# A change to a kernel

A Trainium2 kernel in raw Bass. Each change is traced through the code before it is run; then its result is given, and at the end why.

## The inputs

From the reference program:

~~~python
kernel_name = 'mk_prb_d1_jaxref_r8_bf320b'
_drawn_inputs = setup_inputs
def setup_inputs(seed: int=0):
    np.random.seed(seed)
    _w = jnp.asarray
    def _L0_attn_setup():
        import jax, jax.numpy as jnp
        import numpy as np
        B, S, D, H = (2, 256, 256, 16)
        HD = D // H
        NEG = jnp.float32(-1000000000.0)
        key = jax.random.key(seed)
        ks = jax.random.split(key, 6)
        slopes = np.array([2 ** (-8.0 * (i + 1) / H) for i in range(H)], dtype=np.float32)
        return {'hidden_states': jax.random.normal(ks[0], (B, S, D), jnp.float32), 'qkv_w': jax.random.normal(ks[1], (3 * D, D), jnp.float32) * (1.0 / np.sqrt(D)), 'qkv_b': jax.random.normal(ks[2], (3 * D,), jnp.float32) * 0.01, 'out_w': jax.random.normal(ks[3], (D, D), jnp.float32) * (1.0 / np.sqrt(D)), 'out_b': jax.random.normal(ks[4], (D,), jnp.float32) * 0.01, 'alibi_slopes': jnp.asarray(slopes)}
    _L0_attn_in = _L0_attn_setup()
    def _L0_ffn_setup():
        import jax, jax.numpy as jnp
        import numpy as np
        B, S, H = (1, 128, 256)
        F = 128
        E = 16
        K = 2
        NS = 1
        ROUTE_SCALE = 1.0
        key = jax.random.key(seed)
        ks = jax.random.split(key, 8)
        def w(k, shape, fan_in):
            return jax.random.normal(k, shape, jnp.float32) * fan_in ** (-0.5)
        return {'hidden_states': jax.random.normal(ks[0], (B, S, H), jnp.float32), 'gate_w': w(ks[1], (H, E), H), 'expert_bias': jnp.zeros((E,), jnp.float32), 'shared_gate_w': w(ks[2], (H, F * NS), H), 'shared_up_w': w(ks[3], (H, F * NS), H), 'shared_down_w': w(ks[4], (F * NS, H), F * NS), 'experts_gate_up': w(ks[5], (E, H, 2 * F), H), 'experts_down': w(ks[6], (E, F, H), F)}
    _L0_ffn_in = _L0_ffn_setup()
    _d = {'L0_attn_hidden_states': _L0_attn_in['hidden_states'], 'L0_attn_qkv_w': _L0_attn_in['qkv_w'], 'L0_attn_qkv_b': _L0_attn_in['qkv_b'], 'L0_attn_out_w': _L0_attn_in['out_w'], 'L0_attn_out_b': _L0_attn_in['out_b'], 'L0_attn_alibi_slopes': _L0_attn_in['alibi_slopes'], 'L0_ffn_gate_w': _L0_ffn_in['gate_w'], 'L0_ffn_expert_bias': _L0_ffn_in['expert_bias'], 'L0_ffn_shared_gate_w': _L0_ffn_in['shared_gate_w'], 'L0_ffn_shared_up_w': _L0_ffn_in['shared_up_w'], 'L0_ffn_shared_down_w': _L0_ffn_in['shared_down_w'], 'L0_ffn_experts_gate_up': _L0_ffn_in['experts_gate_up'], 'L0_ffn_experts_down': _L0_ffn_in['experts_down']}
    _x0 = _d['L0_attn_hidden_states']
    _d['L0_attn_hidden_states'] = jax.random.normal(jax.random.fold_in(jax.random.key(seed), 1), (2, 1024, 256), dtype=_x0.dtype)
    del _x0
    return _d
def setup_inputs(seed=0):
    import zlib
    import numpy as np
    out = dict(_drawn_inputs(seed))
    spreads = {'L0_ffn_expert_bias': (0.0, 0.1)}
    factors = {'L0_attn_qkv_b': 5.958, 'L0_attn_out_b': 7.617}
    for name, (base, spread) in spreads.items():
        noise = np.random.default_rng([zlib.crc32(name.encode()), seed]).standard_normal(out[name].shape)
        drawn = base * np.exp(spread * noise) if base else spread * noise
        out[name] = jnp.asarray(drawn.astype(out[name].dtype))
    for name, factor in factors.items():
        out[name] = (out[name] * factor).astype(out[name].dtype)
    return out
~~~

## The kernel

This version passes the check below. Parts that the changes do not touch are left out, as marked.

~~~python
from contextlib import ExitStack
import numpy as np
import concourse.bass as bass
import concourse.mybir as mybir
F32 = mybir.dt.float32
F32R = mybir.dt.float32r
BF16 = mybir.dt.bfloat16
I32 = mybir.dt.int32
ALU = mybir.AluOpType
ACT = mybir.ActivationFunctionType
AX = mybir.AxisListType
P = 128
B, S, D, H = 2, 1024, 256, 16
HD = D // H
T = B * S
TT = T // P
KC = D // P
E, F, K_TOP = 16, 128, 2
# ... lines 19 to 21 left out
HG = 4
NG = B * H // HG
QT = S // P
CH = 512
# ... lines 26 to 33 left out
K_EXP = N0 + 3
N_AUX = K_EXP - AUX0
AUXP = H // 2 * N_AUX
STEPS = [(qc, kb) for qc in range(2) for kb in range(4 * qc + 4)]
NS = len(STEPS)
def max_pieces():
    out = [(0, 0, 4), (1, 0, 2), (1, 2, 2)]
    for qt in range(2, QT):
        out += [(qt, j, 1) for j in range(HG)]
# ... lines 43 to 48 stand in the diff
    exp_cost = [CH - max(0, STEPS[s][1] * P - STEPS[s][0] * CH) + 230 for _, s, _ in items]
    pieces = []
    for (ahead, ps), (start, end) in WINDOWS:
        cost = [(1 + PIECES[p][0]) * P * PIECES[p][2] + 200 if p < NP - 1 else 100 for p in ps]
        pieces += [(start + (end - start) * sum(cost[:n]) / sum(cost), ahead, p) for n, p in enumerate(ps)]
    pieces.sort()
    out, now = [], 0
# ... lines 56 to 68 left out
def constants():
# ... lines 70 to 84 left out
    coef[N_ALIBI:, 1, 3] = 1
    e = np.arange(E)
    row = np.concatenate([E - e, (e[None, :] < e[:, None]).ravel(), np.tile(P * e, E), np.repeat(np.arange(NT), E)])
# ... lines 88 to 96 stand in the diff
        "c_sel": sel,
# ... lines 98 to 104 stand in the diff
            return ctx.enter_context(nc.sbuf_tensor(name, shape, dt))
        def sem(name):
            return ctx.enter_context(nc.semaphore(name))
        x_sb = sb("x_sb", [P, TT, D])
        wo_t = sb("wo_t", [P, H // HG, D])
        ident = sb("ident", [P, P])
        cbf = sb("cbf", [P, 5 * P], BF16)
        sel = sb("sel", [P, P])
# ... lines 113 to 121 left out
        mv_pad = sb("mv_pad", [P, 4])
        vg = sb("vg", [P, 2, QT, HG, 32])
        ps = ctx.enter_context(nc.psum_tensor("ps", [P, 8 * CH], F32))
        with nc.sbuf_tensor("xh", [P, KC, T], F32R) as xh, nc.sbuf_tensor("xl", [P, KC, T], F32R) as xl:
            pass
        with nc.sbuf_tensor("rden_x", [P, NG * QT, HG, 32], F32) as rden_x:
            pass
        qs = sb("qs", [P, 2, HG, S], BF16)
        ks = sb("ks", [P, 2, HG, S], BF16)
        with ExitStack() as early:
# ... lines 132 to 137 stand in the diff
            gw = tmp("gw", [P, KC, E])
            gwh = tmp("gwh", [P, KC, E], F32R)
            gwl = tmp("gwl", [P, KC, E], F32R)
            ws = tmp("ws", [P, KC, 2, F])
# ... lines 142 to 149 stand in the diff
            eps_t = tmp("eps_t", [P, 1])
            stats = tmp("stats", [P, TT, 6])
            mv = tmp("mv", [P, TT, 2])
            std = tmp("std", [P, TT])
            rstd = tmp("rstd", [P, TT])
            coef_t = tmp("coef_t", [AUXP, 8])
# ... lines 156 to 158 left out
            cq = tmp("cq", [AUXP, 2, 2])
# ... lines 160 to 166 left out
            etab = tmp("etab", [P, NT * E])
            slot_f = tmp("slot_f", [P, K_TOP, TT])
            eid_f = tmp("eid_f", [P, NT])
# ... lines 170 to 181 stand in the diff
                def now(name, shape, dt=F32):
                    return first.enter_context(nc.sbuf_tensor(name, shape, dt))
                w_nat = now("w_nat", [P, 6, D])
                wo_nat = now("wo_nat", [P, KC, H // HG, HG, 32])
                pos_t = now("pos_t", [AUXP, 2 * S], BF16)
                aux = now("aux", [AUXP, 4, S], BF16)
# ... lines 188 to 195 stand in the diff
            return ps[0:m, n * CH:n * CH + w]
# ... lines 197 to 203 stand in the diff
        s_x = [sem(f"x_loaded{i}") for i in range(4)]
        s_w = sem("w_loaded")
        s_c = sem("consts_loaded")
        s_wo = sem("wo_loaded")
        s_ws = sem("small_weights_loaded")
        s_wgu = sem("expert_gate_up_loaded")
        s_wdn = sem("expert_down_loaded")
        s_zero = sem("zeroed")
        s_clear = sem("slots_cleared")
        s_pool = sem("pool_step")
        s_ln = sem("ln_step")
        s_std = sem("std_ready")
        s_qkb = sem("qk_bias_ready")
        s_small = sem("small_weights_high")
        s_smalll = sem("small_weights_low")
        s_xn = sem("xn_ready")
        s_job = sem("job_ready")
        s_hi = sem("hi_ready")
# ... lines 222 to 228 stand in the diff
        s_r = sem("router_step")
        s_picked = sem("picked_ready")
        s_rank = sem("ranks_ready")
# ... lines 232 to 244 left out
        s_tstep = sem("tile_step")
# ... lines 246 to 254 left out
        s_ld = [[[sem(f"{side}_half{half}_loaded{p}") for p in range(2)] for half in range(2)] for side in "qk"]
# ... lines 256 to 269 left out
        s_dv = sem("divided")
        s_pr = sem("projected")
        s_add = sem("added")
# ... lines 273 to 279 stand in the diff
        X0, R0, V0 = at["x"], at["r"], at["v"]
        QKJ = [n for n, j in enumerate(JOBS) if j[0] == "qk"]
        NJ, NQK = len(JOBS), len(QKJ)
        HI_OF = [sum(j[0] in ("w", "x", "qk") for j in JOBS[:n + 1]) for n in range(NJ)]
# ... lines 284 to 290 stand in the diff
        def _(sp):
            sp.dma_start(w_nat[:, :, :], qkv_w.rearrange("(c p) k -> p c k", p=P)).then_inc(s_w, DMA)
            xv = x.rearrange("b (t p) d -> p (b t) d", p=P)
# ... lines 294 to 327 stand in the diff
            def store_tile(k, u):
                sp.wait_ge(s_yo, k + 1)
# ... lines 330 to 338 stand in the diff
                cols = slice(half * CH, (half + 1) * CH)
# ... lines 340 to 349 stand in the diff
                             auxd[side, bass.ds(g, 1), :, 0:rows, cols].rearrange("g j r s -> r (g j) s")
                             ).then_inc(done, DMA)
            def store_neg(g, par):
                sp.wait_ge(s_n, g + 1)
# ... lines 354 to 360 left out
            with sp.Fori(0, NT // 4 - 1) as i:
                for u in range(4):
                    sp.wait_ge(s_tx, i * 4 + u + 1)
# ... lines 364 to 368 left out
            def group(g, par, ahead):
                if ahead >= 2:
                    sp.wait_ge(s_st, g * (HG * NS) + HG * 4)
                    load(0, g + 2, par, 0)
                    sp.wait_ge(s_st, g * (HG * NS) + HG * 8)
# ... lines 374 to 376 left out
                if ahead >= 2:
                    sp.wait_ge(s_st, g * (HG * NS) + HG * NS)
# ... lines 379 to 385 left out
            for t in range(TT):
                sp.wait_ge(s_add, t + 1)
                sp.dma_start(yv[:, t, :], x_sb[:, t, :]).then_inc(s_y, DMA)
            sp.wait_ge(s_y, DMA * TT)
        @block.gpsimd
        def _(pool):
            g_ = nc.gpsimd
            step = [0]
            def link(ins):
                ins.then_inc(s_pool, 1)
                step[0] += 1
                pool.wait_ge(s_pool, step[0])
            g_.memset(y_out[:, :, :], 0.0).then_inc(s_zero, 1)
            g_.memset(wo_nat[:, :, :, :, :], 0.0).then_inc(s_zero, 1)
            g_.memset(eps_t[:, :], LN_EPS).then_inc(s_zero, 1)
            g_.memset(mv_pad[:, 0:1], 0.0).then_inc(s_pv, PV_CREDIT)
# ... lines 402 to 407 stand in the diff
            link(g_.tensor_copy(sl[:, 1, :], slr[:, 1, :]))
            link(g_.tensor_tensor(slr[:, 2, :], slr[:, 1, :], sl[:, 1, :], ALU.subtract))
            link(g_.tensor_copy(sl[:, 2, :], slr[:, 2, :]))
            for side in range(2):
                c = coef_t[:, 4 * side:4 * side + 4]
# ... lines 413 to 426 left out
            pool.wait_ge(s_free, NJ)
# ... lines 428 to 442 left out
            for n in range(K_TOP * TT):
# ... lines 444 to 456 left out
                g_.tensor_tensor(x_sb[:, t, :], x_sb[:, t, :], yg[:, n % 4, :], ALU.add).then_inc(s_gad, 1)
            copy_next(0, 1)
            with pool.Fori(1, NG // 2 - 1) as i:
                for par in range(2):
                    copy_next(i, par)
# ... lines 462 to 494 stand in the diff
                if kind in ("w", "x", "qk", "r"):
                    act.wait_ge(s_job, n + 1)
                if kind == "w":
                    sc.activation(wh[:, a, b * D:(b + 1) * D], src[:, 0:D], ACT.Copy,
                                  scale=SC if b == 0 else 1.0).then_inc(s_hi, 1)
                elif kind == "x":
                    dst = xh[:, :, 2 * a * P:(2 * a + 2) * P].rearrange("p c (t n) -> p t c n", n=P)
                    sc.activation(dst, src.rearrange("p (t c n) -> p t c n", t=2, c=KC), ACT.Copy).then_inc(s_hi, 1)
                elif kind == "r":
                    sc.activation(prob[:, :, :], src[:, 0:TT * E].rearrange("p (t e) -> p t e", e=E), ACT.Exp,
# ... lines 505 to 536 stand in the diff
                    act.wait_ge(s_h, c - 1)
                sc.activation(th[:, c % 2, :], bank(2 * c), ACT.Tanh, scale=0.5).then_inc(s_th, 1)
            def evacuate_x(k, v):
                act.wait_ge(s_tx, k + 1)
                sc.activation(xt[:, v, :, :], bank(v, KC * P).rearrange("p (c n) -> p c n", c=KC), ACT.Copy
                              ).then_inc(s_xt, 1)
            def tile_tanh(k, v):
                act.wait_ge(s_gu, k + 1)
                sc.activation(te_h[:, v, :], bank(2 + v, F), ACT.Tanh, scale=0.5).then_inc(s_tt, 1)
            def tile_step(k, u, left):
# ... lines 547 to 562 stand in the diff
            def exps(g, s, par):
                qc, kb = STEPS[s]
                lo = max(0, kb * P - qc * CH)
                for j in range(HG):
                    n = HG * s + j
                    act.wait_ge(s_st, g * (HG * NS) + n + 1)
                    if j == 0:
                        act.wait_ge(s_pv, g * NS + s + 1)
                    sc.activation(pt[:, s % 2, j, lo:CH], bank(n % 3)[:, lo:CH], ACT.Exp).then_inc(s_exp, 1)
            def evacuate(g, qc):
                act.wait_ge(s_pv, PV_CREDIT + g * NS + (4 if qc == 0 else NS))
                sc.activation(ot[:, bass.ds(g, 1), qc * CH:(qc + 1) * CH].rearrange("p g s -> p (g s)"),
                              bank(OUT_BANK), ACT.Copy).then_inc(s_ev, 1)
# ... lines 576 to 593 left out
        def _(dve):
            v = nc.vector
            v.memset(mx[:, :, :], 0.0).then_inc(s_mxf, MX_CREDIT)
            for t in range(TT):
                if t % 4 == 0:
                    dve.wait_ge(s_x[t // 4], DMA)
                v.bn_stats(stats[:, t, :], x_sb[:, t, :]).then_inc(s_ln, 1)
# ... lines 601 to 611 stand in the diff
                src = bank(n % 8)
                if kind == "w":
                    dve.wait_ge(s_hi, HI_OF[n])
                    v.scalar_tensor_tensor(wl[:, a, b * D:(b + 1) * D], src[:, 0:D], SC if b == 0 else 1.0,
                                           wh[:, a, b * D:(b + 1) * D], ALU.mult, ALU.subtract).then_inc(s_free, 1)
# ... lines 617 to 622 stand in the diff
                    v.tensor_tensor(xl[:, :, cols].rearrange("p c (t n) -> p t c n", n=P),
                                    src.rearrange("p (t c n) -> p t c n", t=2, c=KC),
                                    xh[:, :, cols].rearrange("p c (t n) -> p t c n", n=P),
                                    ALU.subtract).then_inc(s_free, 1)
                elif kind == "r":
                    route()
                elif kind == "k":
                    place()
# ... lines 631 to 642 stand in the diff
                    b_, kb = t // QT, t % QT
                    dst = v_sb[:, 4 * b_:4 * b_ + 4, kb:kb + 2, :].rearrange("p g t n -> p t g n")
                    v.tensor_tensor(dst, src.rearrange("p (t g n) -> p t g n", t=2, g=4),
                                    vb[:, :].rearrange("p (o g n) -> p o g n", o=1, g=4).to_broadcast([P, 2, 4, HG * HD]),
                                    ALU.add).then_inc(s_free, 1)
            steps = [0]
            def then(ins):
                ins.then_inc(s_r, 1)
# ... lines 651 to 660 left out
            def route():
# ... lines 662 to 682 left out
                v.memset(mv_pad[:, 3:4], 0.0).then_inc(s_free, 1)
            def place():
# ... lines 685 to 700 left out
                then(v.tensor_tensor(et, cnt[:, 2, :].unsqueeze(1).broadcast_to([P, NT, E]), tile_no, ALU.is_le))
                then(v.reduce_sum(eid_f[:, :], et, axis=AX.X))
# ... lines 703 to 718 stand in the diff
                v.scalar_tensor_tensor(th[:, c % 2, :], th[:, c % 2, :], 1.0, bank(2 * c), ALU.add, ALU.mult
                                       ).then_inc(s_ta, 1)
# ... lines 721 to 729 left out
            def tile_hidden(k, w):
                dve.wait_ge(s_tt, k + 1)
                v.scalar_tensor_tensor(te_h[:, w, :], te_h[:, w, :], 1.0, bank(2 + w, F), ALU.add, ALU.mult
                                       ).then_inc(s_tstep, 1)
                dve.wait_ge(s_tstep, k + 1)
# ... lines 735 to 747 stand in the diff
                for u in range(4):
                    tile_step(i * 4 + u, u, 4, i * DMA)
            for u in range(4):
                tile_step(NT - 4 + u, u, 4 - u, (NT // 4 - 1) * DMA)
            def maxima(g, par, p):
# ... lines 753 to 756 left out
                src = ps[:, (4 + 2 * (p % 2)) * CH:(4 + 2 * (p % 2)) * CH + nj * w].rearrange("p (j w) -> p j w", j=nj)
                dst = mx[:, par, :].rearrange("p (j t) -> p j t", j=HG)[:, j0:j0 + nj, qt]
                last = v.reduce_max(dst, src, axis=AX.X)
                last.then_inc(s_mxf, 1)
            def negate(g, par):
                dve.wait_ge(s_mxr, (g + 1) * NP)
                src = bank(6, P, HG * QT)
                v.tensor_scalar(nr[:, par, 0, :], src, -1.0, None, ALU.mult).then_inc(s_nstep, 1)
                dve.wait_ge(s_nstep, g * 2 + 1)
                v.scalar_tensor_tensor(nrf[:, par, :], src, -1.0, nr[:, par, 0, :], ALU.mult,
                                       ALU.subtract).then_inc(s_mxf, 1)
# ... lines 768 to 770 left out
                v.tensor_tensor(nr[:, par, 2, :], nrf[:, par, :], nr[:, par, 1, :], ALU.subtract).then_inc(s_n, 1)
# ... lines 772 to 790 left out
            v.reciprocal(rden[:, :, :], bank(4, NG * QT * HG).rearrange("p (n j) -> p n j", j=HG)).then_inc(s_rden, 1)
            dve.wait_ge(s_gad, K_TOP * TT)
            for b in range(B):
                for n in range(NG * b, NG * (b + 1)):
# ... lines 795 to 797 left out
                    v.tensor_tensor(o, o, bank(n % 4), ALU.mult).then_inc(s_dv, 1)
                for t in range(b * QT, (b + 1) * QT):
                    dve.wait_ge(s_pr, t + 1)
                    v.tensor_tensor(x_sb[:, t, :], x_sb[:, t, :], bank(4 + t % 4, D), ALU.add).then_inc(s_add, 1)
        @block.tensor
        def _(pe):
            te = nc.tensor
            def split_product(out, sides, first=True, last=True):
                ops = [(l, r) for (ah, al, bh, bl) in sides for l, r in ((al, bh), (ah, bl), (ah, bh))]
# ... lines 807 to 813 stand in the diff
                    pe.wait_ge(s_free, n - 7)
# ... lines 815 to 826 stand in the diff
                        ins = te.transpose(out[:, k * P:(k + 1) * P],
                                           xn[:, 2 * a + k // 2, k % 2 * P:(k % 2 + 1) * P], ident[:, :])
                elif kind == "r":
                    pe.wait_ge(s_free, R0)
                    pe.wait_ge(s_smalll, 2)
                    for t in range(TT):
                        ts = slice(t * P, (t + 1) * P)
                        ops = [(l, r) for c in range(KC)
                               for l, r in ((xl[:, c, ts], gwl[:, c, :]), (xl[:, c, ts], gwh[:, c, :]),
                                            (xh[:, c, ts], gwl[:, c, :]), (xh[:, c, ts], gwh[:, c, :]))]
# ... lines 837 to 842 stand in the diff
                                  start=t == 0, stop=t == TT - 1)
                    te.matmul(out[:, 0:TT * E], cbf[:, 3 * P:4 * P], picked[:, :, :].rearrange("p t e -> p (t e)"),
                              start=True, stop=False)
                    for t in range(TT - 1):
                        ins = te.matmul(out[:, (t + 1) * E:TT * E], cbf[:, 4 * P:5 * P],
                                        picked[:, t, :].unsqueeze(1).broadcast_to([P, TT - 1 - t, E]),
                                        start=False, stop=t == TT - 2)
                elif kind == "qk":
                    f, t = slice(a * P, (a + 1) * P), slice(b * CH, (b + 1) * CH)
                    ins = split_product(out, [(wh[:, c, f], wl[:, c, f], xh[:, c, t], xl[:, c, t]) for c in range(KC)])
                else:
                    w = slice(2 * D, 3 * D)
                    for k in range(2):
                        t = slice((2 * a + k) * P, (2 * a + k + 1) * P)
                        ins = split_product(out[:, k * D:(k + 1) * D],
                                            [(xh[:, c, t], xl[:, c, t], wh[:, c, w], wl[:, c, w]) for c in range(KC)])
                ins.then_inc(s_job, 1)
            def shared_down(c):
                pe.wait_ge(s_h, c + 1)
                for t in range(4):
                    ins = te.matmul(ps[:, 2 * c * CH + t * D:2 * c * CH + (t + 1) * D],
                                    hsh[:, c % 2, t * P:(t + 1) * P], wsd[:, :], start=True, stop=True)
                    if t % 2:
                        ins.then_inc(s_sh, 1)
            pe.wait_ge(s_free, NJ)
            for c in range(4):
                t = slice(c * CH, (c + 1) * CH)
                for k in range(2):
                    ins = split_product(bank(2 * c + k), [(wsh[:, m, k, :], wsl[:, m, k, :], xh[:, m, t], xl[:, m, t])
                                                          for m in range(KC)])
                ins.then_inc(s_g1, 1)
# ... lines 874 to 876 left out
            def tile_in(k, u, need):
                pe.wait_ge(s_xin[u], need)
                for c in range(KC):
                    ins = te.transpose(ps[:, (u % 2) * CH + c * P:(u % 2) * CH + (c + 1) * P],
                                       x_in[:, u, c * P:(c + 1) * P], ident[:, :])
                ins.then_inc(s_tx, 1)
            def expert_of(k):
                return pe.value_load(eid[0:1, bass.ds(k, 1)], min_val=0, max_val=E - 1)
            def gate_up(k, w):
                e = expert_of(k)
                pe.wait_ge(s_xt, k + 1)
                for c in range(KC):
                    ins = te.matmul(bank(2 + w, 2 * F), xt[:, w, c, :],
                                    w_gu[:, bass.ds(e, 1), c, :].rearrange("p o f -> p (o f)"),
                                    start=c == 0, stop=c == KC - 1)
                ins.then_inc(s_gu, 1)
            def tile_step(k, u, left, need):
# ... lines 894 to 916 stand in the diff
            def max_scores(g, par, p):
                pe.wait_ge(s_mxf, g * NP + p + 1)
                base = (4 + 2 * (p % 2)) * CH
                if p == NP - 1:
                    pe.wait_ge(s_mxf, MX_CREDIT + g * NP + NP - 1)
                    te.transpose(bank(6, P, HG * QT), mx[:, par, :], ident[:, :]).then_inc(s_mxr, 1)
# ... lines 923 to 925 left out
                for j in range(j0, j0 + nj):
# ... lines 927 to 931 left out
                    ins = te.matmul(ps[:, at + w - P:at + w], idb, mask_q, start=False, stop=True)
                ins.then_inc(s_mxr, 1)
            def exp_scores(g, s, par, heads):
# ... lines 935 to 937 left out
                for j in heads:
                    n = HG * s + j
                    pe.wait_ge(s_exp, g * (HG * NS) + n + 1)
                    out = bank(n % 3)
                    ins = te.matmul(out[:, lo:CH], ks[0:K_EXP, par, j, kb * P:(kb + 1) * P],
                                    qs[0:K_EXP, par, j, qc * CH + lo:(qc + 1) * CH], start=True, stop=not diag)
                    if diag:
                        ins = te.matmul(out[:, lo:lo + P], idb, mask_k, start=False, stop=True)
                    ins.then_inc(s_st, 1)
            def weigh(g, s, par):
                qc, kb = STEPS[s]
                lo = max(0, kb * P - qc * CH)
                pe.wait_ge(s_exp, EXP_CREDIT + g * (HG * NS) + HG * (s + 1))
                if kb == 0:
                    pe.wait_ge(s_ev, g * 2 + qc + 1)
                for j in range(HG):
                    ins = te.matmul(ps[32 * j:32 * j + 32, OUT_BANK * CH + lo:(OUT_BANK + 1) * CH], vg[:, par, kb, j, :],
                                    pt[:, s % 2, j, lo:CH], start=kb == 0, stop=kb == 4 * qc + 3,
                                    tile_position=(0, 32 * j))
                ins.then_inc(s_pv, 1)
            def pair(g, last, count):
                for par in range(2):
                    pe.wait_ge(s_nl[par], count * (3 * DMA))
                    pe.wait_ge(s_vg, g + par + 1)
                    for kind, a, b in [(*x, 0)[:3] for x in ORDER]:
# ... lines 963 to 966 left out
                        elif kind == "max" and not (last and a + par > 1):
                            q = (par + a) % 2
                            if b in (0, FIRST_HALF):
                                for side in range(2):
                                    pe.wait_ge(s_ld[side][int(b > 0)][q], (count + (par + a) // 2) * (LOADS * DMA))
# ... lines 972 to 1023 left out
~~~

## The check

Each version is built for the chip and then run in the instruction-level simulator with its race detector on. The run must end, and the outputs must be finite and agree with the reference within bounds. A version can fail by a data race, a semaphore race, a deadlock, NaN or inf, wrong values, a read of memory that it has not written, or a refusal by the build. The simulator fills memory that was never written with NaN and refuses most reads of bytes that still belong to an earlier tile.

## Change 1, to the kernel above

~~~diff
--- before.py
+++ after.py
@@ -43,6 +43,7 @@
     return out
 PIECES = max_pieces()
 NP = len(PIECES) + 1
+RING = 4
 EARLY = 7
 def schedule():
     items = [("exp", s, j) for s in range(NS) for j in range(HG)]
@@ -88,9 +89,12 @@
     sel = np.zeros((P, P), np.float32)
     for m in range(P):
         sel[m // 32 * 32 + HD, m] = 1
+    perm = np.zeros((P, P), np.float32)
+    perm[k, k // (P // 2) * (P // 2) + k % HD * HG + k // HD % HG] = 1
     lower = (k[:, None] < k[None, :]).astype(np.float32)
     return {
         "c_ident": np.eye(P, dtype=np.float32),
+        "c_perm": perm,
         "c_bf": np.concatenate([np.eye(P), above, above.T, lower, np.ones((P, P))], 1).astype(bf),
         "c_pos": np.tile(np.concatenate([tq, tk], 1), (H // 2, 1)).astype(bf),
         "c_coef": np.tile(coef.reshape(N_AUX, 8), (H // 2, 1)),
@@ -98,7 +102,7 @@
         "c_row": row.astype(np.float32),
     }
 def build(nc, x, qkv_w, qkv_b, out_w, out_b, slopes, gate_w, ebias, sg_w, su_w, sd_w, e_gu, e_dn,
-          c_ident, c_bf, c_pos, c_coef, c_sel, c_row, y):
+          c_ident, c_perm, c_bf, c_pos, c_coef, c_sel, c_row, y):
     ctx = ExitStack()
     with ctx:
         def sb(name, shape, dt=F32):
@@ -132,6 +136,9 @@
             def tmp(name, shape, dt=F32):
                 return early.enter_context(nc.sbuf_tensor(name, shape, dt))
             xn = tmp("xn", [P, TT, D])
+            with ExitStack() as first:
+                parts = first.enter_context(nc.sbuf_tensor("parts", [P, RING, 3, CH], BF16))
+                part_r = first.enter_context(nc.sbuf_tensor("part_r", [P, RING, CH], F32))
             w_gu = tmp("w_gu", [P, E, KC, 2 * F])
             wh = tmp("wh", [P, KC, 3 * D], F32R)
             wl = tmp("wl", [P, KC, 3 * D], F32R)
@@ -142,8 +149,10 @@
             wsh = tmp("wsh", [P, KC, 2, F], F32R)
             wsl = tmp("wsl", [P, KC, 2, F], F32R)
             wsd = tmp("wsd", [P, D])
+            perm = tmp("perm", [P, P])
             qkb = tmp("qkb", [P, 4])
-            qkb_in = tmp("qkb_in", [P, 4])
+            qkb_in = tmp("qkb_in", [4, P])
+            qkb_row = tmp("qkb_row", [4, P])
             vb = tmp("vb", [P, D])
             eb = tmp("eb", [P, E])
             row = tmp("row", [P, E + 2 * E * E + NT * E])
@@ -170,12 +179,8 @@
             y_out = tmp("y_out", [P, 4, D])
             ht = tmp("ht", [P, 2, P])
             with ExitStack() as first:
-                def now(name, shape, dt=F32):
-                    return first.enter_context(nc.sbuf_tensor(name, shape, dt))
-                part_h = now("part_h", [P, 2, CH], BF16)
-                part_m = now("part_m", [P, 2, CH], BF16)
-                part_l = now("part_l", [P, 2, CH], BF16)
-                part_r = now("part_r", [P, 2, CH])
+                te_h = first.enter_context(nc.sbuf_tensor("te_h", [P, 2, F], F32))
+                hh = first.enter_context(nc.sbuf_tensor("hh", [P, 2, F], F32))
             th = tmp("th", [P, 2, CH])
             hsh = tmp("hsh", [P, 2, CH])
             with ExitStack() as first:
@@ -188,8 +193,6 @@
             w_dn = tmp("w_dn", [P, E, D])
             x_in = tmp("x_in", [P, 4, D])
             xt = tmp("xt", [P, 2, KC, P])
-            te_h = tmp("te_h", [P, 2, F])
-            hh = tmp("hh", [P, 2, F])
         pt = sb("pt", [P, 2, HG, CH])
         ot = sb("ot", [P, NG, S])
         def bank(n, w=CH, m=P):
@@ -197,7 +200,7 @@
         idb = cbf[:, 0:P]
         mask_q = cbf[:, P:2 * P]
         mask_k = cbf[:, 2 * P:3 * P]
-        qkd = nc.dram_tensor("qk_parts", [2, NG, 3, HD, HG, S], BF16, kind="Internal").ap()
+        qkd = nc.dram_tensor("qk_parts", [2, 3, NG, HD, HG, S], BF16, kind="Internal").ap()
         auxd = nc.dram_tensor("aux_rows", [2, NG, HG, N_AUX, S], BF16, kind="Internal").ap()
         xsd = nc.dram_tensor("sorted_tokens", [SLOTS, D], F32, kind="Internal").ap()
         ysd = nc.dram_tensor("sorted_outputs", [SLOTS, D], F32, kind="Internal").ap()
@@ -222,7 +225,9 @@
         s_free = sem("bank_freed")
         s_res = sem("residual_ready")
         s_mid = sem("mid_ready")
-        s_parts = [[sem(f"part{k}_stored{i}") for i in range(2)] for k in range(3)]
+        s_parts = [sem(f"parts_stored{i}") for i in range(RING)]
+        s_bias = sem("bias_permuted")
+        s_id = sem("ident_loaded")
         s_aux = sem("aux_ready")
         s_auxst = sem("aux_stored")
         s_prob = sem("router_exp_ready")
@@ -273,7 +278,7 @@
         s_y = sem("y_stored")
         block = ctx.enter_context(nc.Block())
         JOBS = ([("w", kc, c) for kc in range(KC) for c in range(3)] + [("o", oc, 0) for oc in range(2)]
-                + [("x", n, 0) for n in range(TT // 2)] + [("r", 0, 0)]
+                + [("b", 0, 0)] + [("x", n, 0) for n in range(TT // 2)] + [("r", 0, 0)]
                 + [("qk", fc, tc) for tc in range(2) for fc in range(4)] + [("k", 0, 0)]
                 + [("qk", fc, tc) for tc in range(2, 4) for fc in range(4)] + [("v", n, 0) for n in range(TT // 2)])
         at = {kind: next(n for n, j in enumerate(JOBS) if j[0] == kind) for kind in ("x", "r", "v")}
@@ -284,7 +289,7 @@
         OUT_BANK = 3
         EXP_CREDIT, PV_CREDIT, MX_CREDIT = 3, 2, 2
         DMA = 16
-        N_CONST = 11
+        N_CONST = 10
         LOADS = 4
         SC = HD ** -0.5
         @block.sync
@@ -294,34 +299,32 @@
             for n in range(4):
                 sp.dma_start(x_sb[:, 4 * n:4 * n + 4, :], xv[:, 4 * n:4 * n + 4, :]).then_inc(s_x[n], DMA)
             sp.wait_ge(s_zero, 3)
+            sp.wait_ge(s_c, DMA * N_CONST)
+            sp.wait_ge(s_wo, 3 * DMA)
+            sp.wait_ge(s_ws, 4 * DMA)
             xz = xsd.rearrange("(p k) d -> p (k d)", p=P)
             for n in range(NT // 4):
                 sp.dma_start(xz[:, n * 4 * D:(n + 1) * 4 * D], y_out[:, :, :].rearrange("p k d -> p (k d)")
                              ).then_inc(s_clear, DMA)
-            sp.dma_start(w_gu[:, :, :, :], e_gu.rearrange("e (c p) f -> p e c f", p=P)).then_inc(s_wgu, DMA)
             for n in range(4):
                 side, half = n // 2, n % 2
                 sp.wait_ge(s_aux, n + 1)
                 for b in range(B):
                     sp.dma_start(auxd[side, b * 4 + 2 * half:b * 4 + 2 * half + 2].rearrange("g j r s -> (g j r) s"),
                                  aux[:, n, :]).then_inc(s_auxst, DMA)
-            for i in range(NQK):
-                _, fc, tc = JOBS[QKJ[i]]
-                side, half = fc // 2, fc % 2
-                b, s0 = tc // 2, tc % 2 * CH
-                for part, buf in enumerate((part_h, part_m, part_l)):
-                    if part == 0:
-                        sp.wait_ge(s_hi, HI_OF[QKJ[i]])
-                    else:
-                        sp.wait_ge((s_mid, s_free)[part - 1], (i, QKJ[i])[part - 1] + 1)
-                    g0 = b * 4 + 2 * half
-                    for g in range(2):
-                        dst = qkd[side, g0 + g, part, :, :, s0:s0 + CH].rearrange("d j s -> j d s")
-                        sp.dma_start(dst, buf[g * P // 2:(g + 1) * P // 2, i % 2, :]
-                                     ).then_inc(s_parts[part][i % 2], DMA)
             sp.wait_ge(s_job, X0)
             sp.wait_ge(s_auxst, 4 * B * DMA)
             sp.dma_start(w_dn[:, :, :], e_dn.rearrange("e f d -> f e d")).then_inc(s_wdn, DMA)
+            for i in range(NQK):
+                _, fc, tc = JOBS[QKJ[i]]
+                side, g0 = fc // 2, tc // 2 * 4 + fc % 2 * 2
+                cols = slice(tc % 2 * CH, (tc % 2 + 1) * CH)
+                sp.wait_ge(s_free, QKJ[i] + 1)
+                sp.dma_start(qkd[side, :, g0:g0 + 2, :, :, cols].rearrange("n g d j s -> (g d j) n s"),
+                             parts[:, i % RING, :, :]).then_inc(s_parts[i % RING], DMA)
+            for stored in s_parts:
+                sp.wait_ge(stored, DMA * NQK // RING)
+            sp.dma_start(w_gu[:, :, :, :], e_gu.rearrange("e (c p) f -> p e c f", p=P)).then_inc(s_wgu, DMA)
             sp.wait_ge(s_scat, K_TOP * TT * DMA)
             def load_tile(k, u):
                 sp.dma_start(x_in[:, u, :], xsd[bass.ds(k * P, P), :]).then_inc(s_xin[u], DMA)
@@ -330,9 +333,6 @@
                 sp.dma_start(ysd[bass.ds(k * P, P), :], y_out[:, u, :]).then_inc(s_ys[u], DMA)
             for k in range(4):
                 load_tile(k, k)
-            for stored in s_parts:
-                for i in range(2):
-                    sp.wait_ge(stored[i], DMA * NQK)
             sp.wait_ge(s_sh, TT // 2)
             def load(side, g, par, half):
                 dst, order, done = (qs, ks)[side], (Q_PARTS, K_PARTS)[side], s_ld[side][half][par]
@@ -340,10 +340,10 @@
                 for t0, n in ((0, 3), (3, 2), (5, 1)):
                     p0 = order[t0]
                     if side == 0:
-                        src = qkd[0, bass.ds(g, 1), p0:p0 + 1, :, :, cols].rearrange("g n d j s -> (g n) d j s")
+                        src = qkd[0, p0:p0 + 1, bass.ds(g, 1), :, :, cols].rearrange("n g d j s -> (g n) d j s")
                         src = src.broadcast_to([n, HD, HG, CH])
                     else:
-                        src = qkd[1, bass.ds(g, 1), 0:n, :, :, cols].rearrange("g n d j s -> (g n d) j s")
+                        src = qkd[1, 0:n, bass.ds(g, 1), :, :, cols].rearrange("n g d j s -> (g n) d j s")
                     sp.dma_start(dst[HD * t0:HD * (t0 + n), par, :, cols], src).then_inc(done, DMA)
                 rows = (N_ALIBI, N_AUX)[side]
                 sp.dma_start(dst[AUX0:AUX0 + rows, par, :, cols],
@@ -402,6 +402,8 @@
             g_.memset(mv_pad[:, 1:2], 0.0).then_inc(s_ev, 1)
             link(g_.memset(vg[:, :, :, :, :], 0.0))
             link(g_.memset(vg[:, :, :, :, HD:HD + 1], 1.0))
+            g_.tensor_copy(qkb_row[:, :].rearrange("p (g d j) -> p g j d", j=HG, d=HD),
+                           qkb_in[:, :].rearrange("p (g j d) -> p g j d", j=HG, d=HD)).then_inc(s_bias, 1)
             pool.wait_ge(s_c, DMA * N_CONST)
             link(g_.tensor_copy(sl[:, 0, :], slope_in[:, :]))
             link(g_.tensor_tensor(slr[:, 1, :], slope_in[:, :], sl[:, 0, :], ALU.subtract))
@@ -462,33 +464,28 @@
         @block.scalar
         def _(act):
             sc = nc.scalar
-            for dst, src in ((ident, c_ident), (cbf, c_bf), (pos_t, c_pos), (coef_t, c_coef), (sel, c_sel)):
+            act.dma_start(ident[:, :], c_ident).then_inc(s_id, DMA)
+            act.dma_start(perm[:, :], c_perm).then_inc(s_id, DMA)
+            for dst, src in ((cbf, c_bf), (pos_t, c_pos), (coef_t, c_coef), (sel, c_sel)):
                 act.dma_start(dst[:, :], src).then_inc(s_c, DMA)
             for half in range(2):
                 heads = slopes[half * H // 2:(half + 1) * H // 2].rearrange("(h o) -> h o", o=1)
                 act.dma_start(slope_in[:, half:half + 1], heads.unsqueeze(1).broadcast_to([H // 2, N_AUX, 1])
                               ).then_inc(s_c, DMA)
-            act.dma_start(qkb_in[:, :], qkv_b[0:2 * D].rearrange("(c p) -> p c", p=P),
-                          allow_slow_non_contiguous=True).then_inc(s_c, DMA)
+            act.dma_start(qkb_in[:, :], qkv_b[0:2 * D].rearrange("(c p) -> c p", p=P)).then_inc(s_c, DMA)
             act.dma_start(vb[:, :], qkv_b[2 * D:3 * D].partition_broadcast(P)).then_inc(s_c, DMA)
             act.dma_start(row[:, :], c_row.partition_broadcast(P)).then_inc(s_c, DMA)
             act.dma_start(eb[:, :], ebias.partition_broadcast(P)).then_inc(s_c, DMA)
             act.wait_ge(s_zero, 2)
             for oc in range(KC):
-                for hg in range(H // HG):
-                    act.dma_start(wo_nat[:, oc, hg, :, 0:HD],
-                                  out_w[oc * P:(oc + 1) * P, hg * HG * HD:(hg + 1) * HG * HD].rearrange(
-                                      "p (j d) -> p j d", d=HD)).then_inc(s_wo, DMA)
+                act.dma_start(wo_nat[:, oc, :, :, 0:HD].rearrange("p g j d -> p (g j) d"),
+                              out_w[oc * P:(oc + 1) * P, :].rearrange("p (h d) -> p h d", d=HD)).then_inc(s_wo, DMA)
             act.dma_start(wo_nat[:, :, 0, 0, HD:HD + 1].rearrange("p c o -> p (c o)"),
                           out_b.rearrange("(c p) -> p c", p=P), allow_slow_non_contiguous=True).then_inc(s_wo, DMA)
             act.dma_start(gw[:, :, :], gate_w.rearrange("(c p) e -> p c e", p=P)).then_inc(s_ws, DMA)
             act.dma_start(ws[:, :, 0, :], sg_w.rearrange("(c p) f -> p c f", p=P)).then_inc(s_ws, DMA)
             act.dma_start(ws[:, :, 1, :], su_w.rearrange("(c p) f -> p c f", p=P)).then_inc(s_ws, DMA)
             act.dma_start(wsd[:, :], sd_w).then_inc(s_ws, DMA)
-            act.wait_ge(s_c, DMA * N_CONST)
-            sc.activation(qkb[:, 0:2], qkb_in[:, 0:2], ACT.Copy, scale=SC).then_inc(s_qkb, 1)
-            sc.activation(qkb[:, 2:4], qkb_in[:, 2:4], ACT.Copy).then_inc(s_qkb, 1)
-            act.wait_ge(s_qkb, 2)
             def high(n):
                 kind, a, b = JOBS[n]
                 src = bank(n % 8)
@@ -505,32 +502,29 @@
                                   scale=-1.0).then_inc(s_prob, 1)
                 elif kind == "qk":
                     i = QKJ.index(n)
-                    if i >= 2:
-                        act.wait_ge(s_parts[0][i % 2], 2 * DMA * (i // 2))
-                        act.wait_ge(s_res, i - 1)
-                    sc.activation(part_h[:, i % 2, :], src, ACT.Identity, bias=qkb[:, a:a + 1]).then_inc(s_hi, 1)
+                    if i == 0:
+                        act.wait_ge(s_qkb, 2)
+                    if i >= RING:
+                        act.wait_ge(s_parts[i % RING], DMA * (i // RING))
+                    sc.activation(parts[:, i % RING, 0, :], src, ACT.Identity, bias=qkb[:, a:a + 1]).then_inc(s_hi, 1)
                     if i:
                         middle(i - 1)
             def middle(i):
                 act.wait_ge(s_res, i + 1)
-                if i >= 2:
-                    act.wait_ge(s_parts[1][i % 2], 2 * DMA * (i // 2))
-                    act.wait_ge(s_free, QKJ[i - 2] + 1)
-                sc.activation(part_m[:, i % 2, :], part_r[:, i % 2, :], ACT.Copy).then_inc(s_mid, 1)
+                sc.activation(parts[:, i % RING, 1, :], part_r[:, i % RING, :], ACT.Copy).then_inc(s_mid, 1)
             for n in range(X0):
+                high(n)
+            act.wait_ge(s_ln, 2 * TT)
+            act.wait_ge(s_zero, 3)
+            sc.activation(std[:, :], mv[:, :, 1], ACT.Sqrt, bias=eps_t[:, :]).then_inc(s_std, 1)
+            for n in range(X0, R0):
                 high(n)
             act.wait_ge(s_ws, 4 * DMA)
             sc.activation(gwh[:, :, :], gw[:, :, :], ACT.Copy).then_inc(s_small, 1)
             sc.activation(wsh[:, :, :, :], ws[:, :, :, :], ACT.Copy).then_inc(s_small, 1)
-            act.wait_ge(s_ln, 2 * TT)
-            act.wait_ge(s_zero, 3)
-            sc.activation(std[:, :], mv[:, :, 1], ACT.Sqrt, bias=eps_t[:, :]).then_inc(s_std, 1)
-            for n in range(X0, NJ):
+            for n in range(R0, NJ):
                 high(n)
             middle(NQK - 1)
-            for stored in s_parts:
-                for i in range(2):
-                    act.wait_ge(stored[i], DMA * NQK)
             for c in range(4):
                 act.wait_ge(s_g1, c + 1)
                 if c >= 2:
@@ -547,16 +541,18 @@
                 v = u % 2
                 act.wait_ge(s_tht, k + 1)
                 sc.activation(ht[:, v, :], bank(4 + v, P), ACT.Copy).then_inc(s_ht, 1)
-                if left > 1:
-                    tile_tanh(k + 1, 1 - v)
                 if left > 2:
-                    evacuate_x(k + 2, v)
-            evacuate_x(0, 0)
-            evacuate_x(1, 1)
-            tile_tanh(0, 0)
+                    tile_tanh(k + 2, v)
+                if left > 3:
+                    evacuate_x(k + 3, 1 - v)
+            for k in range(2):
+                evacuate_x(k, k)
+            for k in range(2):
+                tile_tanh(k, k)
+            evacuate_x(2, 0)
             with act.Fori(0, NT // 4 - 1) as i:
                 for u in range(4):
-                    tile_step(i * 4 + u, u, 4)
+                    tile_step(i * 4 + u, u, 4 + 3)
             for u in range(4):
                 tile_step(NT - 4 + u, u, 4 - u)
             sc.activation(std[:, 0:1], std[:, 1:2], ACT.Exp).then_inc(s_exp, EXP_CREDIT)
@@ -601,11 +597,6 @@
             for t in range(TT):
                 dve.wait_ge(s_ln, t + 1)
                 v.bn_aggr(mv[:, t, :], stats[:, t, :]).then_inc(s_ln, 1)
-            dve.wait_ge(s_pool, 2 + 5 + 10)
-            for n in range(4):
-                side, half = n // 2, n % 2
-                v.tensor_scalar(aux[:, n, :], pos_t[:, side * S:(side + 1) * S], cq[:, side, half:half + 1], None,
-                                ALU.mult).then_inc(s_aux, 1)
             def low(n):
                 kind, a, b = JOBS[n]
                 dve.wait_ge(s_job, n + 1)
@@ -617,6 +608,11 @@
                 elif kind == "o":
                     v.tensor_copy(wo_t[:, :, a * P:(a + 1) * P],
                                   src.rearrange("p (g n) -> p g n", n=P)).then_inc(s_free, 1)
+                elif kind == "b":
+                    v.tensor_scalar(qkb[:, 0:2], src[:, 0:2], SC, None, ALU.mult).then_inc(s_qkb, 1)
+                    v.tensor_copy(qkb[:, 2:4], src[:, 2:4]).then_inc(s_qkb, 1)
+                    dve.wait_ge(s_qkb, 2)
+                    v.memset(mv_pad[:, 2:3], 0.0).then_inc(s_free, 1)
                 elif kind == "x":
                     dve.wait_ge(s_hi, HI_OF[n])
                     cols = slice(2 * a * P, (2 * a + 2) * P)
@@ -631,12 +627,10 @@
                 elif kind == "qk":
                     i = QKJ.index(n)
                     dve.wait_ge(s_hi, HI_OF[n])
-                    v.scalar_tensor_tensor(part_r[:, i % 2, :], src, qkb[:, a:a + 1], part_h[:, i % 2, :],
+                    v.scalar_tensor_tensor(part_r[:, i % RING, :], src, qkb[:, a:a + 1], parts[:, i % RING, 0, :],
                                            ALU.add, ALU.subtract).then_inc(s_res, 1)
                     dve.wait_ge(s_mid, i + 1)
-                    if i >= 2:
-                        dve.wait_ge(s_parts[2][i % 2], 2 * DMA * (i // 2))
-                    v.tensor_tensor(part_l[:, i % 2, :], part_r[:, i % 2, :], part_m[:, i % 2, :],
+                    v.tensor_tensor(parts[:, i % RING, 2, :], part_r[:, i % RING, :], parts[:, i % RING, 1, :],
                                     ALU.subtract).then_inc(s_free, 1)
                 else:
                     t = 2 * a
@@ -703,16 +697,23 @@
                 v.tensor_scalar(eid[:, :], eid_f[:, :], float(E - 1), None, ALU.min).then_inc(s_free, 1)
             for n in range(X0):
                 low(n)
-            dve.wait_ge(s_small, 2)
-            v.tensor_tensor(gwl[:, :, :], gw[:, :, :], gwh[:, :, :], ALU.subtract).then_inc(s_smalll, 1)
-            v.tensor_tensor(wsl[:, :, :, :], ws[:, :, :, :], wsh[:, :, :, :], ALU.subtract).then_inc(s_smalll, 1)
             dve.wait_ge(s_std, 1)
             v.reciprocal(rstd[:, :], std[:, :]).then_inc(s_ln, 1)
             dve.wait_ge(s_ln, 2 * TT + 1)
             for t in range(TT):
                 v.tensor_scalar(xn[:, t, :], x_sb[:, t, :], mv[:, t, 0:1], rstd[:, t:t + 1],
                                 ALU.subtract, ALU.mult).then_inc(s_xn, 1)
-            for n in range(X0, NJ):
+            for n in range(X0, R0):
+                low(n)
+            dve.wait_ge(s_small, 2)
+            v.tensor_tensor(gwl[:, :, :], gw[:, :, :], gwh[:, :, :], ALU.subtract).then_inc(s_smalll, 1)
+            v.tensor_tensor(wsl[:, :, :, :], ws[:, :, :, :], wsh[:, :, :, :], ALU.subtract).then_inc(s_smalll, 1)
+            dve.wait_ge(s_pool, 2 + 5 + 10)
+            for n in range(4):
+                side, half = n // 2, n % 2
+                v.tensor_scalar(aux[:, n, :], pos_t[:, side * S:(side + 1) * S], cq[:, side, half:half + 1], None,
+                                ALU.mult).then_inc(s_aux, 1)
+            for n in range(R0, NJ):
                 low(n)
             for c in range(4):
                 dve.wait_ge(s_th, c + 1)
@@ -735,13 +736,14 @@
                 v.scalar_tensor_tensor(hh[:, w, :], te_h[:, w, :], 0.5, ps[:, (2 + w) * CH + F:(2 + w) * CH + 2 * F],
                                        ALU.mult, ALU.mult).then_inc(s_hh, 1)
             def tile_step(k, u, left, stored):
-                if left > 1:
-                    tile_hidden(k + 1, (u + 1) % 2)
                 dve.wait_ge(s_dn, k + 1)
                 if stored is not None:
                     dve.wait_ge(s_ys[u], stored)
                 v.tensor_copy(y_out[:, u, :], bank(6 + u % 2, D)).then_inc(s_yo, 1)
-            tile_hidden(0, 0)
+                if left > 2:
+                    tile_hidden(k + 2, u % 2)
+            for k in range(2):
+                tile_hidden(k, k)
             for u in range(4):
                 tile_step(u, u, 4, None)
             with dve.Fori(1, NT // 4 - 1) as i:
@@ -807,7 +809,7 @@
                 for k, (l, r) in enumerate(ops):
                     ins = te.matmul(out, l, r, start=k == 0, stop=k == len(ops) - 1)
                 return ins
-            pe.wait_ge(s_c, DMA * N_CONST)
+            pe.wait_ge(s_id, 2 * DMA)
             for n, (kind, a, b) in enumerate(JOBS):
                 out = bank(n % 8)
                 if n >= 8:
@@ -815,12 +817,16 @@
                 if kind == "w":
                     pe.wait_ge(s_w, DMA)
                     for k in range(2):
-                        ins = te.transpose(out[:, k * P:(k + 1) * P], w_nat[:, 2 * b + k, a * P:(a + 1) * P], ident[:, :])
+                        ins = te.matmul(out[:, k * P:(k + 1) * P], w_nat[:, 2 * b + k, a * P:(a + 1) * P],
+                                        (perm, perm, ident)[b][:, :], start=True, stop=True)
                 elif kind == "o":
-                    pe.wait_ge(s_wo, 9 * DMA)
+                    pe.wait_ge(s_wo, 3 * DMA)
                     for hg in range(H // HG):
                         ins = te.transpose(out[:, hg * P:(hg + 1) * P],
                                            wo_nat[:, a, hg, :, :].rearrange("p j d -> p (j d)"), ident[:, :])
+                elif kind == "b":
+                    pe.wait_ge(s_bias, 1)
+                    ins = te.transpose(out[:, 0:4], qkb_row[:, :], ident[0:4, 0:4])
                 elif kind == "x":
                     pe.wait_ge(s_xn, 2 * a + 2)
                     for k in range(4):
@@ -837,6 +843,7 @@
                         for k, (l, r) in enumerate(ops):
                             ins = te.matmul(out[:, t * E:(t + 1) * E], l, r, start=k == 0, stop=k == len(ops) - 1)
                 elif kind == "k":
+                    pe.wait_ge(s_c, DMA * N_CONST)
                     pe.wait_ge(s_picked, 1)
                     for t in range(TT):
                         te.matmul(out[:, TT * E:TT * E + E], cbf[:, 4 * P:5 * P], picked[:, t, :],
@@ -894,23 +901,25 @@
                 w = u % 2
                 pe.wait_ge(s_hh, k + 1)
                 te.transpose(bank(4 + w, P), hh[:, w, :], ident[:, :]).then_inc(s_tht, 1)
-                if left > 1:
-                    gate_up(k + 1, 1 - w)
                 if left > 2:
-                    tile_in(k + 2, (u + 2) % 4, need)
+                    gate_up(k + 2, w)
+                if left > 3:
+                    tile_in(k + 3, (u + 3) % 4, need)
                 e = expert_of(k)
                 pe.wait_ge(s_ht, k + 1)
                 te.matmul(bank(6 + w, D), ht[:, w, :], w_dn[:, bass.ds(e, 1), :].rearrange("p o f -> p (o f)"),
                           start=True, stop=True).then_inc(s_dn, 1)
             pe.wait_ge(s_sha, TT // 2)
-            tile_in(0, 0, DMA)
-            tile_in(1, 1, DMA)
+            for k in range(2):
+                tile_in(k, k, DMA)
             pe.wait_ge(s_wgu, DMA)
             pe.wait_ge(s_wdn, DMA)
-            gate_up(0, 0)
+            for k in range(2):
+                gate_up(k, k)
+            tile_in(2, 2, DMA)
             with pe.Fori(0, NT // 4 - 1) as i:
                 for u in range(4):
-                    tile_step(i * 4 + u, u, 4, (i + (u + 2) // 4 + 1) * DMA)
+                    tile_step(i * 4 + u, u, 4 + 3, (i + (u + 3) // 4 + 1) * DMA)
             for u in range(4):
                 tile_step(NT - 4 + u, u, 4 - u, NT // 4 * DMA)
             pe.wait_ge(s_yo, NT)
~~~

### Trace

1. Hunks in diff order.
 - `RING = 4`; a `perm` matrix and `c_perm` input.
 - `parts`, `part_r` share the bytes where `w_gu` begins; `perm`, `qkb_in` [4,P] and `qkb_row` [4,P] are added.
 - `te_h`, `hh` move under `th`; the old `part_*` buffers go.
 - `qkd` becomes [2,3,NG,HD,HG,S]; `s_parts` becomes 4 semaphores; `s_bias`, `s_id` are new.
 - Job `b` is added before the `x` jobs; `N_CONST` goes from 11 to 10.
 - SP: extra waits, one store per qk job, and `w_gu` loaded after the stores.
 - Pool: a permuting copy of `qkb_in` to `qkb_row`.
 - ACT: new DMA order, `s_id`, merged `wo_nat` loads, a ring in `high`/`middle`, later small weights.
 - DVE: `b` job, ring, aux products moved to just before `R0`.
 - PE: `w` by matmul with `perm`, `b` transpose, an `s_c` wait at `k`, and a deeper expert-tile pipeline.

2. Constant counts. `s_c` now receives `cbf`, `pos_t`, `coef_t`, `sel` (4), two `slope_in` loads, `qkb_in`, `vb`, `row`, `eb`: 4+2+4 = 10, so 160 matches `DMA * N_CONST`. `s_id` receives `ident` and `perm`: 32, met by `pe.wait_ge(s_id, 2 * DMA)`. `s_wo` receives one load per `oc` plus the bias load: 3, equal to `3 * DMA`. `s_ws` still receives 4. These all close.

3. Permutation. Row k = (g,j,d) goes to column `k//64*64 + k%16*4 + k//16%4`, which is g*64 + d*4 + j. The matmul gives `w_nat.T @ perm`, so its output columns are ordered (g,d,j). The store's `"n g d j s -> (g d j) n s"` has the same order. The bias copy writes its (g,j,d) view at g*64+d*4+j. The three orders agree.

4. Who writes `qkb_in` before the new Pool copy? The writer is `act.dma_start(qkb_in[:, :], ...).then_inc(s_c, DMA)`, the seventh DMA counted on `s_c`. The reader is `g_.tensor_copy(qkb_row..., qkb_in...).then_inc(s_bias, 1)`.
 In Pool order, the instructions are: memsets of `y_out`, `wo_nat`, `eps_t`, `mv_pad[0:1]`, `mv_pad[1:2]`; two linked memsets of `vg`; this copy; and only then `pool.wait_ge(s_c, DMA * N_CONST)`.
 The only Pool waits before the copy are those inside `link`, on `s_pool` at 1 and 2, and these count Pool's own memsets. Nothing in that chain includes the ACT-queue DMA.

5. Could another edge order the pair? No Pool wait before the copy names a semaphore that ACT, SP or a DMA raises. `s_id` is waited for by PE alone, and `s_zero` is raised by Pool, not awaited there. The memsets (1024 elements each for `y_out` and `wo_nat`, 2048 for `vg`) may delay the copy long enough for the DMA to land, but elapsed time is no order. The Trainium skill's DMA page says the data has landed only once the full completion increment has arrived. The read therefore races with the DMA write to `qkb_in`. If the DMA is late the copy reads NaN fill; if it is early the value is right but the pair is still unordered.

6. Does the later chain hide it? PE waits for `s_bias` ≥ 1, transposes `qkb_row` into bank 0 (job 8), and DVE writes `qkb`. These edges order the readers of `qkb_row` and `qkb`; they do not order the read of `qkb_in`. The suspicion stays open as a fault.

7. Job `b` otherwise. With 6 `w` and 2 `o` jobs, n = 8. PE waits `s_free` ≥ 1 for bank 0. DVE reads the bank twice, raising `s_qkb` to 2, waits for 2, then frees the bank by the `mv_pad[:, 2:3]` memset. ACT waits `s_qkb` ≥ 2 at i = 0. `HI_OF` skips `b`, and `high` does nothing for it. It closes.

8. Ring of parts. For i = 4, ACT waits `s_parts[0]` ≥ 16; for i = 9, `s_parts[1]` ≥ 32; for i = 15, `s_parts[3]` ≥ 48. Each slot gets one store per use, ending at 64 = `DMA * NQK // RING`. The store waits `s_free` ≥ `QKJ[i] + 1`, raised after DVE writes part 2, which itself follows `s_mid` ≥ i+1 and the ACT write of part 1. `part_r[i % 4]` is rewritten by DVE after its own wait for `s_mid` of i-4. `w_gu` overwrites this space only after all four final `s_parts` waits. No fault there.

9. Start-up order. SP waits for `s_aux`, now produced by DVE before `R0`; DVE needs `s_std`, `s_small` and `s_pool` 17. ACT gives `s_std` before the `x` jobs and `s_small` after `high(R0 - 1)`, whose producers need no SP store beyond the first loads. SP's `s_c`, `s_wo`, `s_ws` waits depend on ACT DMAs and `s_zero`. No cycle appears. `eb`, `row` and `vb` are first used by DVE after `s_pool` 17, which follows Pool's `s_c` wait.

10. Expert pipeline. At k = 0: PE transposes `hh[0]`, runs `gate_up(2,0)` and `tile_in(3,3)`. Bank 2 was last read by DVE's `tile_hidden(0,0)`, covered by `s_hh` ≥ 1. `tile_in(3)` overwrites bank 1, read by `evacuate_x(1)`, covered by `s_xt` ≥ 3 inside `gate_up(2)`. `te_h[0]` is rewritten after `s_gu` ≥ 3, itself after `s_hh` ≥ 1.
 A middle trip, i = 1, u = 1, k = 5, loads tile 8 in slot 0 with need (1+1+1)*16 = 48, its third load. At k = NT-3, left = 3 runs `gate_up(NT-1)` and no `tile_in`; at NT-2 neither runs. Counts close.

11. `te_h`/`hh` under `th`: each is 2*128*4 = 1024 bytes, 2048 against `th`'s 4096. Their first writes follow PE's `gate_up`, issued after its `s_sha` wait and after `shared_down`, which waited on `s_h`. The body raising `s_h` is left out; no fault shows in the printed lines.

12. Weighing. The one certain fault is step 4: a DMA write and a Pool read of `qkb_in` with no ordering edge on any schedule, met near the start. NaN or an unwritten read would need a late DMA and is only possible. The race detector is expected to report the pair first.

Verdict before the run: it fails with a data race (chance of passing: 4 in 100).

### Result

The version read memory that it had not written, or went out of bounds.

~~~text
RuntimeError: Attempt to read data for sbuf tensor qkb_in (id: 42) accessed memory that's uninitialized
~~~

## Trying a fix

Step 4 found this fault. The message names `qkb_in` (id 42) as uninitialized: Pool's copy to `qkb_row` runs before `pool.wait_ge(s_c, DMA * N_CONST)`, the wait that covers its load, so it can read before the data lands. The copy has to follow that wait at 160.

~~~diff
--- before.py
+++ after.py
@@ -403,7 +403,7 @@
             link(g_.memset(vg[:, :, :, :, :], 0.0))
             link(g_.memset(vg[:, :, :, :, HD:HD + 1], 1.0))
+            pool.wait_ge(s_c, DMA * N_CONST)
             g_.tensor_copy(qkb_row[:, :].rearrange("p (g d j) -> p g j d", j=HG, d=HD),
                            qkb_in[:, :].rearrange("p (g j d) -> p g j d", j=HG, d=HD)).then_inc(s_bias, 1)
-            pool.wait_ge(s_c, DMA * N_CONST)
             link(g_.tensor_copy(sl[:, 0, :], slope_in[:, :]))
             link(g_.tensor_tensor(slr[:, 1, :], slope_in[:, :], sl[:, 0, :], ALU.subtract))
~~~

All ten `s_c` increments of 16 are issued before ACT's first wait, so Pool's wait at 160 closes without a cycle and orders the read after the load. The copy raises only `s_bias`, so every `s_pool` count stays. No space changes. The remaining risk is a second fault hidden so far: the reuse of bytes by `parts`, `te_h` and `hh`, or the deeper expert pipeline, where some lines are left out. The printed counts close there, which favours a pass. Chance of passing: 85 in 100.

The patched version passed the check.

The run confirms that the patched version passes; it was not run on a chip. The patch cures the fault, because the full count of `s_c` now stands before the read. PE's job `b` waits for `s_bias`, so it and the later jobs now follow all ten `s_c` loads, while the `w` and `o` jobs still need no `s_c`. The copy did not strictly have to follow the wait at 160: a semaphore of its own for the `qkb_in` load, awaited in full by Pool, would order the read as well. No other printed place needs mending.

## Why change 1 failed

The deciding rule is in the DMA page of the Trainium skill: the data has landed only once the full completion increment has arrived. Before the change, ACT stood at `act.wait_ge(s_c, DMA * N_CONST)` before its two activations read `qkb_in`; the change removed that wait along with them and gave the read to Pool.

A chip would be exposed too: no edge orders the read, so it can take stale SBUF bytes, and wrong biases would then reach `qkb` through job `b`.

The trace in hindsight. Steps 4 and 5 found the right pair. The miss is in step 12: "NaN or an unwritten read would need a late DMA and is only possible. The race detector is expected to report the pair first." A missing order does not settle which report comes first. The check as stated refuses a read of memory that was not written. `qkb_in` loads seventh among the `s_c` loads, behind `ident` and `perm` as well, while Pool has only seven memsets ahead of the copy, so an unwritten read was a live first report. The printed code gives no timings that settle it.

Step 5 also says that with a late DMA "the copy reads NaN fill", though the check fails an unwritten read as such. The patched version passed, which agrees with the other steps finding no second fault.

To carry over. When a new instruction reads a buffer that a DMA loads, check that a wait for that DMA's full semaphore count is ordered before the read, either on the reading engine or on an engine whose later signal the reading engine has waited for, directly or through other engines' waits and signals. If it is absent, weigh an unwritten read as the first report along with a race.
